# A change to a kernel

A Trainium2 kernel in raw Bass. Each change is traced through the code before it is run; then its result is given, and at the end why.

## The inputs

From the reference program:

~~~python
kernel_name = 'mk_adaln_d1_jaxref_r4_a360af'
_drawn_inputs = setup_inputs
def setup_inputs(seed: int=0):
    np.random.seed(seed)
    _w = jnp.asarray
    def _L0_attn_setup():
        import jax, jax.numpy as jnp
        import numpy as np
        EPS = 1e-15
        HEAD_DIM = 32
        PAD_VAL = 1.0
        key = jax.random.key(seed)
        k1, k2, k3, k4 = jax.random.split(key, 4)
        B, N, C = (2, 1024, 512)
        s = 1.0 / np.sqrt(C).astype(np.float32)
        x = jax.random.normal(k1, (B, N, C), jnp.float32)
        w_qkv = jax.random.normal(k2, (3 * C, C), jnp.float32) * s
        w_proj = jax.random.normal(k3, (C, C), jnp.float32) * s
        b_proj = jax.random.normal(k4, (C,), jnp.float32) * 0.01
        return {'x': x, 'w_qkv': w_qkv, 'w_proj': w_proj, 'b_proj': b_proj}
    _L0_attn_in = _L0_attn_setup()
    def _L0_ffn_setup():
        import jax, jax.numpy as jnp
        import numpy as np
        E = 8
        K = 2
        DIM = 512
        INTER = 352
        N_SHARED = 2
        STD = 0.02
        key = jax.random.key(seed)
        ks = jax.random.split(key, 9)
        B, S = (2, 512)
        return {'x': jax.random.normal(ks[0], (B, S, DIM), dtype=jnp.float32), 'gate_w': jax.random.normal(ks[1], (E, DIM), dtype=jnp.float32) * STD, 'router_bias': jnp.zeros((E,), dtype=jnp.float32), 'W1': jax.random.normal(ks[2], (E, DIM, INTER), dtype=jnp.float32) * STD, 'W3': jax.random.normal(ks[3], (E, DIM, INTER), dtype=jnp.float32) * STD, 'W2': jax.random.normal(ks[4], (E, INTER, DIM), dtype=jnp.float32) * STD, 'sw1': jax.random.normal(ks[5], (N_SHARED * INTER, DIM), dtype=jnp.float32) * STD, 'sw3': jax.random.normal(ks[6], (N_SHARED * INTER, DIM), dtype=jnp.float32) * STD, 'sw2': jax.random.normal(ks[7], (DIM, N_SHARED * INTER), dtype=jnp.float32) * STD}
    _L0_ffn_in = _L0_ffn_setup()
    _L0_c = _w((lambda *s: np.random.randn(*s).astype(np.float32) * 0.05)(4, 512))
    _L0_wmod = _w((lambda *s: np.random.randn(*s).astype(np.float32) * 0.05)(512, 6 * 512) * 512 ** (-0.5))
    _d = {'L0_attn_x': _L0_attn_in['x'], 'L0_attn_w_qkv': _L0_attn_in['w_qkv'], 'L0_attn_w_proj': _L0_attn_in['w_proj'], 'L0_attn_b_proj': _L0_attn_in['b_proj'], 'L0_ffn_gate_w': _L0_ffn_in['gate_w'], 'L0_ffn_router_bias': _L0_ffn_in['router_bias'], 'L0_ffn_W1': _L0_ffn_in['W1'], 'L0_ffn_W3': _L0_ffn_in['W3'], 'L0_ffn_W2': _L0_ffn_in['W2'], 'L0_ffn_sw1': _L0_ffn_in['sw1'], 'L0_ffn_sw3': _L0_ffn_in['sw3'], 'L0_ffn_sw2': _L0_ffn_in['sw2'], 'L0_c': _L0_c, 'L0_wmod': _L0_wmod}
    _x0 = _d['L0_attn_x']
    _d['L0_attn_x'] = jax.random.normal(jax.random.fold_in(jax.random.key(seed), 1), (4, 1024, 512), dtype=_x0.dtype)
    del _x0
    return _d
def setup_inputs(seed=0):
    import zlib
    import numpy as np
    out = dict(_drawn_inputs(seed))
    spreads = {'L0_ffn_router_bias': (0.0, 0.8)}
    factors = {'L0_attn_w_qkv': 5.444,
     'L0_attn_w_proj': 5.11,
     'L0_attn_b_proj': 8.0,
     'L0_ffn_gate_w': 8.0,
     'L0_ffn_W1': 7.974,
     'L0_ffn_W3': 7.808,
     'L0_ffn_W2': 7.806,
     'L0_ffn_sw1': 4.003,
     'L0_ffn_sw3': 3.918,
     'L0_ffn_sw2': 3.91,
     'L0_c': 2.848,
     'L0_wmod': 2.84}
    for name, (base, spread) in spreads.items():
        noise = np.random.default_rng([zlib.crc32(name.encode()), seed]).standard_normal(out[name].shape)
        drawn = base * np.exp(spread * noise) if base else spread * noise
        out[name] = jnp.asarray(drawn.astype(out[name].dtype))
    for name, factor in factors.items():
        out[name] = (out[name] * factor).astype(out[name].dtype)
    return out
~~~

## The kernel

This version passes the check below. Parts that the changes do not touch are left out, as marked.

~~~python
from contextlib import ExitStack
import concourse.bass as bass
from concourse import mybir
F32 = mybir.dt.float32
F16 = mybir.dt.float16
I32 = mybir.dt.int32
U32 = mybir.dt.uint32
ALU = mybir.AluOpType
ACT = mybir.ActivationFunctionType
AX = mybir.AxisListType
P = 128
B, N, C = 4, 1024, 512
HEAD = 32
T = B * N
TILES = T // P
BT = N // P
KC = C // P
E, TOP = 8, 2
INTER = 352
# ... lines 20 to 27 left out
VKW = P + 4
# ... lines 29 to 31 left out
GAB, SB, CB = range(3)
UP_COLS = KC * 2 * SHARED
SH_COLS = UP_COLS + SH_TILES * C
PIECE = SH_COLS // TILES
LAG = BT + 1
TAIL = LAG + 3
STEPS_PER_SLOT = 2
TAIL_STEPS = STEPS_PER_SLOT * TAIL
CHUNKS = TILES // 2
EARLY_STEPS = SH_TILES * CHUNKS
X_RING, QT_RING, HT_RING, XR_RING, X2_RING, H2T_RING, STAGE_RING, W_RING = 4, 10, 3, 2, 3, 3, 6, 4
G_RING, GB_RING, Y_RING = 4, 3, 3
# ... lines 44 to 48 left out
SPLITS_LAST = {-2: (5,), -1: (7, 8, 9)}
PAIR_RING = 4
TURNS_FROM = TAIL_STEPS + 11
# ... lines 52 to 64 stand in the diff
    if count > 0:
        eng.wait_ge(sem, count)
def ring_use(i, ring):
    return 16 * (i // ring + 1)
def ring_uses(total, j, ring):
    return 16 * len(range(j, total, ring))
# ... lines 71 to 75 left out
def rows_of(dram, i):
    return dram[i * P:(i + 1) * P, :]
# ... lines 78 to 82 left out
        k, which = q // 2, q % 2
# ... lines 84 to 89 left out
def w_turn(q):
    if q < TAIL_STEPS:
        return range(q // 2, q // 2 + 1) if q % 2 else range(0)
# ... lines 93 to 98 stand in the diff
    return q >= SH_TILES and q % SH_TILES == 1
def list_turn(q):
    return range(q - TURNS_FROM, q - TURNS_FROM + 1) if tile(q - TURNS_FROM) else range(0)
def step_width(j):
    return P if j < SH_TILES - 1 else SH_HALF
def sync_program(nc, m, sp):
# ... lines 105 to 143 left out
    def load_rows_f(b):
        at_least(sp, m.h_done, 8 * b - 8)
        for r, src in ((SA, m.mod_d[b, 0:C]), (CA, m.mod_d[b, C:2 * C])):
            sp.dma_start(m.rows_f[:, b % 2, r, :], src.partition_broadcast(P)).then_inc(m.rows_f_loaded[b % 2], 16)
# ... lines 148 to 155 stand in the diff
        at_least(sp, m.wp_lo, p - 1)
        sp.dma_start(m.wp_raw[:, p % 2, :], m.wproj_t[k * P:(k + 1) * P, :]).then_inc(m.wp_loaded[p % 2], 16)
# ... lines 158 to 165 left out
    def shared_step(q):
# ... lines 167 to 169 left out
        if j == 2 and n == 1:
            sp.wait_ge(m.s_gb_loaded, 48)
            sp.dma_start(m.out[T:T + P, :], m.s_gb[:, 0, :]).then_inc(m.spare_stored, 16)
        if j == 4 and n in (BT // 2 + 1, BT + 1):
# ... lines 174 to 180 stand in the diff
        sp.dma_start(m.wmod[:, k, 0:2 * C], m.wmod_d[k * P:(k + 1) * P, 0:2 * C]).then_inc(m.wmod_loaded[k], 16)
    for n in range(KC):
        sp.dma_start(m.stage[:, n, :], m.pieces[n][0]).then_inc(m.stage_loaded[n], 16)
    load_x(1)
    load_x(2)
    for s in range(-3, TILES + TAIL):
        t = s - LAG
# ... lines 188 to 193 stand in the diff
        store_x2(t - 2)
# ... lines 195 to 222 stand in the diff
        turn_h2(t - 2)
        if s == TILES:
# ... lines 225 to 231 stand in the diff
                shared_step(STEPS_PER_SLOT * (s - TILES) + r)
    for q in range(TAIL_STEPS, EARLY_STEPS):
        shared_step(q)
    def turn_g(t):
        if t < SLOT_TILES:
            if t == 2:
                sp.wait_ge(m.up_done, EARLY_STEPS - SH_TILES)
            sp.wait_ge(m.gathered[t % G_RING], ring_use(t, G_RING))
            at_least(sp, m.h3_done, t - G_RING + 1)
            sp.dma_start_transpose(m.xt[t % G_RING][:, :, :], m.g[t % G_RING][:, :]).then_inc(m.xt_loaded[t % G_RING], 16)
# ... lines 242 to 245 left out
def gpsimd_program(nc, m, pool):
# ... lines 247 to 256 left out
    def shift(i):
        if tile(i):
            pool.wait_ge(m.scaled, i + 1)
            at_least(pool, m.h_lo, i - 1)
            pool.tensor_tensor(m.h[:, i % 2, :], m.cen[:, i % 2, :], m.rows_f[:, (i // BT) % 2, SA, :], ALU.add).then_inc(m.h_done, 1)
# ... lines 262 to 265 left out
    def shift2(t):
        if tile(t):
            pool.wait_ge(m.scaled2, t + 1)
            at_least(pool, m.h2_lo, t - 1)
            pool.tensor_tensor(m.h2[:, t % 2, :], m.cen2[:, t % 2, :], m.rows_b[:, (t // BT) % 2, SB, :], ALU.add).then_inc(m.h2_done, 1)
    def add_bias(t):
        if tile(t):
            if t % BT == 0:
                pool.wait_ge(m.rows_b_loaded[(t // BT) % 2], 64 * (t // BT // 2 + 1))
            pool.wait_ge(m.xr_loaded[t % XR_RING], ring_use(t, XR_RING))
            at_least(pool, m.x2_done, t - 1)
            pool.tensor_tensor(m.xg[:, t % 2, :], m.xr[:, t % XR_RING, :], m.rows_b[:, (t // BT) % 2, GAB, :], ALU.add).then_inc(m.xg_done, 1)
# ... lines 278 to 281 left out
    def wp_scale(b, k):
        p = KC * b + k
        if k == 0:
            pool.wait_ge(m.rows_b_loaded[b % 2], 64 * (b // 2 + 1))
        pool.wait_ge(m.wp_loaded[p % 2], ring_use(p, 2))
        pool.tensor_tensor(m.wp_raw[:, p % 2, :], m.wp_raw[:, p % 2, :], m.rows_ga[:, :], ALU.mult).then_inc(m.wp_mul, 1)
    def add_shared(n):
        for u in range(2):
# ... lines 290 to 292 left out
            pool.indirect_dma_start(m.out, bass.IndirectOffsetOnAxis(ap=m.row_no[:, t:t + 1], axis=0), m.s_sum[:, u, :], None,
                                    compute_op=ALU.add).then_inc(m.shared_added[u], 16)
# ... lines 295 to 297 left out
    for s in range(-3, TILES + TAIL):
        t = s - LAG
        if s == 0:
            step(pool.memset(m.ident[:, :], 0.0))
            step(pool.affine_select(out=m.ident[:, :], in_=m.ident[:, :], compare_op=ALU.not_equal, fill=1.0,
# ... lines 303 to 305 left out
        if s == 2:
            step(pool.memset(m.heads[:, :], VK_SCALE))
            step(pool.affine_select(out=m.heads[:, :], in_=m.heads[:, :], compare_op=ALU.is_ge, fill=0.0,
                                    base=0, pattern=[[-HEAD, 4]], channel_multiplier=1))
            step(pool.affine_select(out=m.heads[:, :], in_=m.heads[:, :], compare_op=ALU.is_ge, fill=0.0,
                                    base=HEAD - 1, pattern=[[HEAD, 4]], channel_multiplier=-1))
            step(pool.tensor_copy(m.head_mask[:, :].rearrange("p (h e) -> p h e", h=4),
                                  m.heads[:, :].unsqueeze(2).to_broadcast([P, 4, HEAD])))
        shift(s + 2)
# ... lines 315 to 327 stand in the diff
            for q in range(STEPS_PER_SLOT * (s - TILES), STEPS_PER_SLOT * (s - TILES + 1)):
                if add_due(q):
# ... lines 330 to 344 left out
    pool.tensor_copy(m.values[:, :, :, 0], m.token_no[:, :].unsqueeze(1).to_broadcast([P, TOP, TILES])).then_inc(m.r_consts, 1)
    pool.iota(m.spare_row[:, :], [[1, 1]], base=T, channel_multiplier=1, allow_small_or_imprecise_dtypes=True).then_inc(m.r_consts, 1)
    def gather(t):
        if t < SLOT_TILES:
            r = t % G_RING
            at_least(pool, m.xt_loaded[r], 16 * (t // G_RING))
            pool.indirect_dma_start(m.g[r][:, :], None, m.h2_d,
                                    bass.IndirectOffsetOnAxis(ap=m.slot_token[:, t:t + 1], axis=0)).then_inc(m.gathered[r], 16)
# ... lines 353 to 358 left out
    def scatter(t):
        pool.wait_ge(m.ey_ready, t + 1)
        at_least(pool, m.scattered, 16 * t)
        pool.indirect_dma_start(m.out, bass.IndirectOffsetOnAxis(ap=m.slot_row[:, t:t + 1], axis=0), m.y[:, t % Y_RING, :], None,
                                compute_op=ALU.add).then_inc(m.scattered, 16)
    for q in range(TAIL_STEPS, EARLY_STEPS):
# ... lines 365 to 368 left out
    gather(0)
    gather(1)
    pool.wait_ge(m.s_t1_done, 3 * BT)
    gather_gate(0)
    pool.wait_ge(m.at_lo, EARLY_STEPS)
    gather(2)
# ... lines 375 to 387 stand in the diff
    def stats(i):
        if tile(i):
# ... lines 390 to 395 left out
            v.tensor_scalar(m.rstd[:, i % 4, :], m.mv[:, i % 4, 1:2], LN_EPS, None, ALU.add).then_inc(m.stat, 1)
    def centre(i):
        if tile(i):
# ... lines 399 to 402 left out
            v.scalar_tensor_tensor(out=m.cen[:, i % 2, :], in0=m.xb[:, i % X_RING, :], scalar=m.mv[:, i % 4, 0:1],
                                   in1=m.rows_f[:, (i // BT) % 2, CA, :], op0=ALU.subtract, op1=ALU.mult).then_inc(m.cen_done, 1)
# ... lines 405 to 423 left out
    def key_value_sums(b):
# ... lines 425 to 428 left out
        for j in range(2):
            v.tensor_tensor(m.vk_tmp[:, 2 * j:2 * j + 2, 0:P], m.ps_vk[j][:, :, 0:P],
                            m.head_mask[:, :].unsqueeze(1).to_broadcast([P, 2, P]), ALU.mult).then_inc(m.vk_part, 1)
            v.tensor_tensor(m.vk_tmp[:, 2 * j:2 * j + 2, P:VKW], m.heads[:, :].unsqueeze(1).to_broadcast([P, 2, 4]),
                            m.ps_vk[j][:, :, P:P + 1].to_broadcast([P, 2, 4]), ALU.mult).then_inc(m.vk_part, 1)
# ... lines 434 to 436 left out
    def sh_low(i):
        if tile(i):
            v.wait_ge(m.s_hi, i + 1)
            cols = slice(i * PIECE, (i + 1) * PIECE)
            v.scalar_tensor_tensor(out=m.sh[:, 1, cols], in0=m.sstage[:, i % 2, :], scalar=SCALE, in1=m.sh[:, 0, cols],
                                   op0=ALU.mult, op1=ALU.subtract).then_inc(m.s_lo, 1)
# ... lines 443 to 473 left out
    def centre2(t):
        if tile(t):
            if t % BT == 0:
                v.wait_ge(m.rows_b_loaded[(t // BT) % 2], 64 * (t // BT // 2 + 1))
            v.wait_ge(m.stat2, 3 * t + 2)
            at_least(v, m.h2_done, t - 1)
            v.scalar_tensor_tensor(out=m.cen2[:, t % 2, :], in0=m.x2[:, t % X2_RING, :], scalar=m.mv2[:, t % 2, 0:1],
                                   in1=m.rows_b[:, (t // BT) % 2, CB, :], op0=ALU.subtract, op1=ALU.mult).then_inc(m.cen2_done, 1)
# ... lines 482 to 485 left out
    def wp_low(b, k):
        p = KC * b + k
        v.wait_ge(m.wp_hi, p + 1)
        v.scalar_tensor_tensor(out=m.wproj[:, b % 2, k, 1, :], in0=m.wp_raw[:, p % 2, :], scalar=SCALE, in1=m.wproj[:, b % 2, k, 0, :],
                               op0=ALU.mult, op1=ALU.subtract).then_inc(m.wp_lo, 1)
    def split_low(n):
        dst = m.pieces[n][1]
        v.wait_ge(m.stage_hi, n + 1)
        v.scalar_tensor_tensor(out=dst[:, 1, :], in0=m.stage[:, n % STAGE_RING, :], scalar=SCALE, in1=dst[:, 0, :],
                               op0=ALU.mult, op1=ALU.subtract).then_inc(m.stage_lo, 1)
    def multiply(q):
        n, j = q // SH_TILES, q % SH_TILES
        v.wait_ge(m.silu, q + 1)
        if j < SH_TILES - 1:
            v.scalar_tensor_tensor(out=m.s_act[:, q % 2, :], in0=m.ps_h[j % 3][:, 1, :], scalar=1.0 / SCALE,
                                   in1=m.s_act[:, q % 2, :], op0=ALU.mult, op1=ALU.mult).then_inc(m.act_done, 1)
        else:
            v.wait_ge(m.h3c_done, n + 1)
            v.tensor_tensor(m.s_act[0:SH_HALF, q % 2, :], m.s_h3c[0:SH_HALF, :], m.s_act[0:SH_HALF, q % 2, :], ALU.mult).then_inc(m.act_done, 1)
# ... lines 505 to 513 left out
    def add(n):
        for u in range(2):
            i, t = 2 * n + u, 2 * n + u
            v.wait_ge(m.sy_done, i + 1)
            if n == 0:
                v.wait_ge(m.s_gb_loaded, 48)
            if n in (BT, BT + BT // 2):
                v.wait_ge(m.s_gb_loaded, 64 if n == BT else 80)
            at_least(v, m.shared_added[u], 16 * n)
            v.scalar_tensor_tensor(out=m.s_sum[:, u, :], in0=m.ps_sy[u][:, 0:C], scalar=1.0 / SCALE, in1=m.s_gb[:, (t // BT) % 2, :],
                                   op0=ALU.mult, op1=ALU.mult).then_inc(m.s_t1_done, 1)
    def w_low(p):
        _, dst, rows, cols = w_piece(m, p)
        v.wait_ge(m.w_hi, p + 1)
        v.scalar_tensor_tensor(out=dst[:, 1, :], in0=m.w_stage[0:rows, p % W_RING, 0:cols], scalar=SCALE, in1=dst[:, 0, :],
                               op0=ALU.mult, op1=ALU.subtract).then_inc(m.w_lo, 1)
    mod_steps = 0
    def mod_step(instruction):
        nonlocal mod_steps
# ... lines 533 to 550 stand in the diff
            v.wait_ge(m.silu_done, 1)
            for k in range(KC):
                v.tensor_copy(m.sct_rep[:, k, :], m.sct[:, k, 0:1].to_broadcast([P, P])).then_inc(m.rep_done, 1)
        if s == -2:
            v.wait_ge(m.bc_done, 2)
            v.tensor_scalar(m.rows_f[:, 0, CA, :], m.ps_o[:, 1, :], 1.0, None, ALU.add).then_inc(m.row0_done, 1)
            v.wait_ge(m.row0_done, 2)
# ... lines 558 to 568 left out
        if s == 1:
            v.wait_ge(m.stage_hi, len(m.pieces) + 1)
            v.scalar_tensor_tensor(out=m.gate[:, :, E:2 * E], in0=m.gstage[:, :, :], scalar=SCALE, in1=m.gate[:, :, 0:E],
                                   op0=ALU.mult, op1=ALU.subtract).then_inc(m.stage_lo, 1)
# ... lines 573 to 585 left out
        if s == 0:
            v.wait_ge(m.mod_done, 2)
            v.tensor_scalar(m.mod[:, C:2 * C], m.ps_o[0:B, 0, :], 1.0, None, ALU.add).then_inc(m.mod_copied, 1)
        if s < TILES:
            divide(t)
        if s >= TILES:
            multiply(q + 1)
            low(q)
            if add_due(q + 1):
                add((q + 1) // SH_TILES - 1)
        residual(t - 1)
        stats2(t - 1)
        if 0 < s <= TILES and s % BT == 0:
# ... lines 599 to 612 stand in the diff
    steps = 0
    def step(instruction):
        nonlocal steps
# ... lines 616 to 618 left out
    def sum_logits():
        v.wait_ge(m.l_ready, TILES)
        v.tensor_tensor(m.logits[:, :, 0:E], m.logits[:, :, 0:E], m.logits[:, :, E:2 * E], ALU.add).then_inc(m.logits_ready, 1)
# ... lines 622 to 637 left out
    def pick_second():
        pick(1)
        v.tensor_tensor(m.both[:, :, :], m.choice[:, 0, :, :], m.choice[:, 1, :, :], ALU.add).then_inc(m.both_ready, 1)
# ... lines 641 to 751 left out
def scalar_program(nc, m, act):
# ... lines 753 to 804 left out
    def wp_high(b, k):
        p = KC * b + k
        act.wait_ge(m.wp_mul, p + 1)
        if k == 0:
            at_least(act, m.y_done, 8 * b - 8)
        act.activation(m.wproj[:, b % 2, k, 0, :], m.wp_raw[:, p % 2, :], ACT.Copy, scale=SCALE).then_inc(m.wp_hi, 1)
# ... lines 811 to 838 left out
    def w_load(p):
        if p < E * WP:
            at_least(act, m.w_lo, p - W_RING + 1)
            src, _, rows, cols = w_piece(m, p)
            act.dma_start(m.w_stage[0:rows, p % W_RING, 0:cols], src).then_inc(m.w_loaded[p % W_RING], 16)
# ... lines 844 to 849 left out
    def w_high(p):
        _, dst, rows, cols = w_piece(m, p)
# ... lines 852 to 858 left out
        act.activation(dst[:, 0, :], staged, ACT.Copy, scale=SCALE).then_inc(m.w_hi, 1)
# ... lines 860 to 863 left out
    act.wait_ge(m.c_loaded, 16)
    act.activation(m.sct[:, :, :], m.ct[:, :, :], ACT.Silu).then_inc(m.silu_done, 1)
    act.wait_ge(m.wmod_loaded[KC - 1], 16)
# ... lines 867 to 870 left out
    for s in range(-3, TILES + TAIL):
        t = s - LAG
        if s == -2:
            act.wait_ge(m.bc_done, 1)
            act.activation(m.rows_f[:, 0, SA, :], m.ps_o[:, 0, :], ACT.Copy).then_inc(m.row0_done, 1)
# ... lines 876 to 884 left out
        if s == 1:
            act.wait_ge(m.c_loaded, 48)
            act.activation(m.gate[:, :, 0:E], m.gstage[:, :, :], ACT.Copy, scale=SCALE).then_inc(m.stage_hi, 1)
# ... lines 888 to 891 left out
        for n in SPLITS_LAST.get(s, ()):
# ... lines 893 to 895 left out
        if s == -2:
            load_stage(STAGE_RING + 2)
            load_stage(STAGE_RING + 3)
        v_high(s)
# ... lines 900 to 906 stand in the diff
        if 0 <= s <= 1:
            for k in range(KC):
                cols = slice((2 + 2 * s) * C, (4 + 2 * s) * C)
                act.dma_start(m.wmod[:, k, cols], m.wmod_d[k * P:(k + 1) * P, cols]).then_inc(m.wmod_loaded[k], 16)
# ... lines 911 to 926 stand in the diff
        if s >= TILES:
            q = STEPS_PER_SLOT * (s - TILES)
# ... lines 929 to 957 left out
    def e_high(t):
        act.wait_ge(m.at_done, t + 1)
        at_least(act, m.ey_done, t - 1)
        act.activation(m.at[:, t % 2, 0, :, :], m.ps_a[:, :, :], ACT.Copy).then_inc(m.e_at_hi, 1)
# ... lines 962 to 966 left out
def tensor_program(nc, m, pe):
    def project_k(i):
        if tile(i):
# ... lines 970 to 973 left out
            for k in range(KC):
                mm = split_matmul(nc, m.ps_k[:, :], (m.ht[:, i % HT_RING, k, :], m.ht[:, i % HT_RING, KC + k, :]),
                                  (m.wqkv[:, k, 0, C:2 * C], m.wqkv[:, k, 1, C:2 * C]), k == 0, k == KC - 1)
            mm.then_inc(m.k_done, 1)
    def project_v(i):
        if tile(i):
# ... lines 980 to 982 left out
            for k in range(KC):
                mm = split_matmul(nc, m.ps_v[:, :], (m.ht[:, i % HT_RING, k, :], m.ht[:, i % HT_RING, KC + k, :]),
                                  (m.wqkv[:, k, 0, 2 * C:3 * C], m.wqkv[:, k, 1, 2 * C:3 * C]), k == 0, k == KC - 1)
            mm.then_inc(m.v_done, 1)
    def project_q(i):
        if tile(i):
# ... lines 989 to 991 left out
            for g in range(GRP):
                for k in range(KC):
                    mm = split_matmul(nc, m.ps_q[:, g, :], (m.wqkv[:, k, 0, g * P:(g + 1) * P], m.wqkv[:, k, 1, g * P:(g + 1) * P]),
                                      (m.ht[:, i % HT_RING, k, :], m.ht[:, i % HT_RING, KC + k, :]), k == 0, k == KC - 1)
            mm.then_inc(m.q_done, 1)
    def sum_keys_values(i):
        if tile(i):
# ... lines 999 to 1005 left out
            for g in range(GRP):
                cols = slice(g * P, (g + 1) * P)
# ... lines 1008 to 1012 left out
                mm = nc.tensor.matmul(out, kl, vh, start=False, stop=c == BT - 1, skip_group_check=True)
            mm.then_inc(m.vk_done, 1)
    def attend(t):
        if tile(t):
# ... lines 1017 to 1021 left out
            for g in range(GRP):
                mm = split_matmul(nc, m.ps_o[:, g // 2, (g % 2) * VKW:(g % 2 + 1) * VKW], (m.qt[:, t % QT_RING, 0, g, :], m.qt[:, t % QT_RING, 1, g, :]),
                                  (m.vk[:, b % 2, 0, g, :], m.vk[:, b % 2, 1, g, :]), True, True)
            mm.then_inc(m.o_done, 1)
    def project_out(t):
        if tile(t):
# ... lines 1028 to 1031 left out
            for k in range(KC):
                mm = split_matmul(nc, m.ps_y[:, :], (m.ot[:, t % 2, k, :], m.ot[:, t % 2, KC + k, :]),
                                  (m.wproj[:, b % 2, k, 0, :], m.wproj[:, b % 2, k, 1, :]), k == 0, k == KC - 1)
            mm.then_inc(m.y_done, 1)
    def logits(t):
        if tile(t):
# ... lines 1038 to 1040 left out
            for k in range(KC):
                nc.tensor.matmul(m.ps_l[:, :], m.h2t[:, t % H2T_RING, k, :], m.gate[:, k, :], start=k == 0, stop=False, skip_group_check=True)
                mm = nc.tensor.matmul(m.ps_l[:, 0:E], m.h2t[:, t % H2T_RING, KC + k, :], m.gate[:, k, 0:E], start=False, stop=k == KC - 1, skip_group_check=True)
# ... lines 1044 to 1066 stand in the diff
            pe.wait_ge(m.s_ht_loaded[n % 2], 2 * ring_use(n, 2))
        at_least(pe, m.act_done, q - 2)
        if q == 2:
            pe.wait_ge(m.q_lo, TILES)
        for part in range(2 if j < SH_TILES - 1 else 1):
            for k in range(KC):
                lo = k * 2 * SHARED + (2 * j + part) * P
                mm = split_matmul(nc, m.ps_h[j % 3][:, part, :].rearrange("p (t n) -> p t n", t=2),
                                  (m.sh[:, 0, lo:lo + P], m.sh[:, 1, lo:lo + P]),
                                  (m.s_ht[:, n % 2, :, k, :], m.s_ht[:, n % 2, :, KC + k, :]), k == 0, k == KC - 1)
        mm.then_inc(m.up_done, 1)
# ... lines 1078 to 1096 left out
    for k in range(KC):
        pe.wait_ge(m.wmod_loaded[k], 16)
        for r in (0, 1):
            mm = nc.tensor.matmul(m.ps_o[:, r, :], m.sct_rep[:, k, :], m.wmod[:, k, r * C:(r + 1) * C], start=k == 0, stop=k == KC - 1)
            if k == KC - 1:
                mm.then_inc(m.bc_done, 1)
    modulate(0)
    pe.wait_ge(m.row0_done, 2)
    modulate(1)
    for s in range(TILES + TAIL):
# ... lines 1107 to 1114 left out
            down(q // SH_TILES - 1)
        project_q(s)
# ... lines 1117 to 1126 stand in the diff
                down((q + 1) // SH_TILES - 1)
            project_out(t - 1)
# ... lines 1129 to 1135 stand in the diff
                nc.tensor.matmul(m.ps_r[:, part, :], lhs[:, :], m.both[:, :, :].rearrange("p t e -> p (t e)"),
# ... lines 1137 to 1143 stand in the diff
                                 m.tile_is[:, t % PAIR_RING, k, :, :].rearrange("p t n -> p (t n)"),
                                 start=t == 0 and k == 0, stop=t == TILES - 1 and k == TOP - 1, skip_group_check=True).then_inc(m.pair_used, 1)
    def expert_of(t):
        return pe.value_load(m.eid[0:1, t:t + 1], min_val=0, max_val=E - 1)
    def e_up(t):
        expert = expert_of(t)
        pe.wait_ge(m.xt_loaded[t % G_RING], ring_use(t, G_RING))
        for which, ps, done in ((0, m.ps_h1, m.h1_done), (1, m.ps_h3, m.h3_done)):
            at_least(pe, m.e_act, t)
            cols = slice(which * INTER, (which + 1) * INTER)
            for k in range(KC):
                mm = split_matmul(nc, ps[:, 0:INTER], (m.xt[t % G_RING][:, k, :], m.xt[t % G_RING][:, KC + k, :]),
                                  (m.w13[:, bass.ds(expert, 1), k, 0, cols].rearrange("p o n -> p (o n)"),
                                   m.w13[:, bass.ds(expert, 1), k, 1, cols].rearrange("p o n -> p (o n)")), k == 0, k == KC - 1)
            mm.then_inc(done, 1)
    def e_turn(t):
        pe.wait_ge(m.e_act, t + 1)
        at_least(pe, m.e_at_lo, t)
        for k in range(IT):
            mm = nc.tensor.transpose(m.ps_a[:, k, :], m.a[:, t % 2, k * P:(k + 1) * P], m.ident[:, :])
        mm.then_inc(m.at_done, 1)
    def e_down(t):
# ... lines 1166 to 1168 left out
        for k in range(IT):
            w = min(P, INTER - k * P)
            mm = split_matmul(nc, m.ps_ey[:, 0:C], (m.at[0:w, t % 2, 0, k, :], m.at[0:w, t % 2, 1, k, :]),
                              (m.w2[0:w, bass.ds(expert, 1), k, 0, :].rearrange("p o n -> p (o n)"),
                               m.w2[0:w, bass.ds(expert, 1), k, 1, :].rearrange("p o n -> p (o n)")), k == 0, k == IT - 1)
        mm.then_inc(m.ey_done, 1)
# ... lines 1175 to 1188 left out
def place_buffers(nc, m):
    def region(start, end):
        at = start
        def sb(name, shape, dt):
            nonlocal at
            size = 4
            for n in shape[1:]:
                size = size * n
            size = size if dt != F16 else size // 2
            t = nc.alloc_sbuf_tensor_at(name, shape, dt, offset=at)
            at += (size + 31) // 32 * 32
            assert at <= end, (name, at, end)
            return t
# ... lines 1202 to 1211 left out
    sb = region(FIRST, KEPT)
    m.ident = sb("ident", [P, P], F32)
# ... lines 1214 to 1227 left out
    m.sct = sb("sct", [P, KC, B], F32)
# ... lines 1229 to 1236 left out
    sb = region(SHARED_AT, BACK_AT)
# ... lines 1238 to 1247 left out
    sb = region(BACK_AT, END)
# ... lines 1249 to 1254 left out
    m.rows_ga = sb("rows_ga", [P, C], F32)
# ... lines 1256 to 1263 left out
    m.ol = sb("ol", [P, 2, 2, C], F16)
    m.ot = sb("ot", [P, 2, 2 * KC, P], F16)
# ... lines 1266 to 1277 stand in the diff
    m.s_ht = sb("s_ht", [P, 2, 2, 2 * KC, P], F16)
    m.s_gb = sb("s_gb", [P, 2, C], F32)
# ... lines 1280 to 1283 left out
    sb = region(W_STAGE_AT, W_AT)
    m.w_stage = sb("w_stage", [P, W_RING, C], F32)
    sb = region(W_AT, W_END)
# ... lines 1287 to 1289 left out
    sb = region(NAMES_AT, W_END)
# ... lines 1291 to 1294 left out
    m.before = sb("before", [P, P], F16)
# ... lines 1296 to 1321 left out
    sb = region(NAMES_AT, W_END)
# ... lines 1323 to 1326 left out
    sb = region(NAMES_AT + 2 * TILES * E * 4, W_END)
# ... lines 1328 to 1331 left out
    m.g = [(first, first, second, second)[j](f"g{j}", [P, 2 * C], F16) for j in range(G_RING)]
    m.xt = [(first, first, third, third)[j](f"xt{j}", [P, 2 * KC, P], F16) for j in range(G_RING)]
    m.gbr = [region(at, at + 2048)(f"gbr{j}", [P, C], F32) for j, at in enumerate((GATE_AT, ACT_AT, T1_AT))]
    m.y = region(AT_AT, AT_AT + 6144)("y", [P, Y_RING, C], F32)
    sb = region(W_END, END)
    m.a = sb("a", [P, 2, IT * P], F32)
    m.at = sb("at", [P, 2, 2, IT, P], F16)
def name_semaphores(m, sem):
    def ring(name, n):
        return [sem(f"{name}{j}") for j in range(n)]
    m.c_loaded, m.silu_done, m.rep_done, m.bc_done = sem("c_loaded"), sem("silu_done"), sem("rep_done"), sem("bc_done")
    m.row0_done = sem("row0_done")
    m.wmod_loaded, m.stage_loaded = ring("wmod_loaded", KC), ring("stage_loaded", STAGE_RING)
    m.stage_hi, m.stage_lo = sem("stage_hi"), sem("stage_lo")
    m.mod_done, m.mod_copied, m.mod_step, m.mod_stored = sem("mod_done"), sem("mod_copied"), sem("mod_step"), sem("mod_stored")
    m.consts = sem("consts")
    m.x_loaded, m.s_loaded, m.ht_loaded = ring("x_loaded", X_RING), ring("s_loaded", 2), ring("ht_loaded", HT_RING)
    m.rows_f_loaded, m.rows_b_loaded, m.wp_loaded = ring("rows_f_loaded", 2), ring("rows_b_loaded", 2), ring("wp_loaded", 2)
# ... lines 1350 to 1355 left out
    m.xr_loaded, m.ot_loaded, m.h2t_loaded = ring("xr_loaded", XR_RING), ring("ot_loaded", 2), ring("h2t_loaded", H2T_RING)
    m.x2_stored, m.hl2_stored, m.h2t_stored = ring("x2_stored", X2_RING), ring("hl2_stored", 2), ring("h2t_stored", H2T_RING)
# ... lines 1358 to 1362 left out
    m.s_gb_loaded, m.up_done, m.silu, m.h3c_done = sem("s_gb_loaded"), sem("up_done"), sem("silu"), sem("h3c_done")
# ... lines 1364 to 1368 left out
    m.w_loaded, m.w_hi, m.w_lo = ring("w_loaded", W_RING), sem("w_hi"), sem("w_lo")
    m.gathered, m.xt_loaded, m.gbr_loaded = ring("gathered", G_RING), ring("xt_loaded", G_RING), ring("gbr_loaded", GB_RING)
# ... lines 1371 to 1374 left out
def adaln_block(nc, x, wqkv_t, wproj_t, b_proj, gate_t, router_bias, w1_d, w3_d, w2_d, sh_flat, c_t, wmod_d, out):
    m = Parts()
    m.x, m.wqkv_t, m.wproj_t, m.b_proj, m.gate_t, m.router_bias = x, wqkv_t, wproj_t, b_proj, gate_t, router_bias
    m.w1_d, m.w3_d, m.w2_d, m.sh_flat, m.c_t, m.wmod_d, m.out = w1_d, w3_d, w2_d, sh_flat, c_t, wmod_d, out
# ... lines 1379 to 1385 stand in the diff
        def ps(name, shape):
            return ctx.enter_context(nc.psum_tensor(name, shape, F32))
        bank_k, bank_v, bank_q = ps("ps_kh", [P, C]), ps("ps_vh", [P, C]), ps("ps_qh", [P, C])
        bank_s = [ps(f"ps_vs{j}", [P, C]) for j in range(2)]
        bank_o, bank_y = ps("ps_o", [P, 2, C]), ps("ps_y", [P, C])
        m.ps_k, m.ps_v, m.ps_q = bank_k, bank_v, bank_q[:, :].rearrange("p (g n) -> p g n", g=GRP)
# ... lines 1392 to 1400 stand in the diff
        m.ps_list = bank_o[:, 1, 0:LISTED * SLOT_TILES].rearrange("p (t n) -> p t n", n=LISTED)
        m.ps_h1, m.ps_h3 = bank_o[:, 0, :], bank_o[:, 1, :]
        m.ps_a = bank_y[:, 0:IT * P].rearrange("p (k n) -> p k n", k=IT)
# ... lines 1404 to 1421 left out
def kernel(L0_attn_x, L0_attn_w_qkv, L0_attn_w_proj, L0_attn_b_proj, L0_ffn_gate_w, L0_ffn_router_bias, L0_ffn_W1,
           L0_ffn_W3, L0_ffn_W2, L0_ffn_sw1, L0_ffn_sw3, L0_ffn_sw2, L0_c, L0_wmod):
    import numpy as np
    import concourse.bacc as bacc
    from concourse.bass_utils import run_bass_kernel_spmd as run
    def t(a):
        return np.ascontiguousarray(np.asarray(a).T)
    sw1, sw3, sw2 = t(L0_ffn_sw1), t(L0_ffn_sw3), t(L0_ffn_sw2)
    turns = [w[:, j * P:(j + 1) * P] for j in range(SH_TILES) for w in (sw1, sw3)]
    up = np.concatenate(turns, axis=1).reshape(KC, P, 2 * SHARED).transpose(1, 0, 2).reshape(P, -1)
    down = np.zeros((SH_TILES * P, C), sw2.dtype)
    down[:SHARED] = sw2
    down[SHARED:] = sw2[5 * P:]
# ... lines 1435 to 1441 stand in the diff
        "wmod_d": np.ascontiguousarray(L0_wmod),
    }
# ... lines 1444 to 1448 left out
    return r.results[0]["out_0"][0:T].reshape(B, N, C)
~~~

## The check

Each version is built for the chip and then run in the instruction-level simulator with its race detector on. The run must end, and the outputs must be finite and agree with the reference within bounds. A version can fail by a data race, a semaphore race, a deadlock, NaN or inf, wrong values, a read of memory that it has not written, or a refusal by the build. The simulator fills memory that was never written with NaN and refuses most reads of bytes that still belong to an earlier tile.

## Change 1, to the kernel above

~~~diff
--- before.py
+++ after.py
@@ -52,13 +52,12 @@
 LISTED = 3
 PICKED = 4
 BIG = 1e30
-LIST_STEP = TURNS_FROM + TILES + 1
+LIST_STEP = TURNS_FROM + TILES + 2
 LAST_PIECES = 6
 SHARED_PIECES = (E - 1) * WP
 TAIL_PIECES = TAIL
 VK_OPS = 6
-GA, GB, SHIFT, GAIN, GAB_ROW = range(5)
-MOD_ROWS = 5
+MODS = 6
 class Parts:
     pass
 def at_least(eng, sem, count):
@@ -93,6 +92,11 @@
     if q < EARLY_STEPS - LAST_PIECES:
         return spread(TAIL_PIECES, E * WP, q - TAIL_STEPS, EARLY_STEPS - LAST_PIECES - TAIL_STEPS)
     return range(0)
+def wp_turn(s):
+    b, k = (s - 5) // BT, (s - 5) % BT
+    if BT < s <= TILES and k < KC:
+        return ((b, k),) if b else ()
+    return ((0, 0),) if s == 7 else ((0, 1),) if s == 8 else ((0, 2), (0, 3)) if s == 9 else ()
 def down_due(q):
     return q >= SH_TILES and q % SH_TILES == 0
 def add_due(q):
@@ -148,8 +152,8 @@
     def load_rows_b(b):
         at_least(sp, m.h2_done, 8 * b - 8)
         at_least(sp, m.wp_mul, KC * b)
-        sp.dma_start(m.rows_ga[:, :], m.mod2_d[GA, b, :].partition_broadcast(P)).then_inc(m.rows_b_loaded[b % 2], 16)
-        for r, src in ((GAB, m.mod2_d[GAB_ROW, b, :]), (SB, m.mod2_d[SHIFT, b, :]), (CB, m.mod2_d[GAIN, b, :])):
+        sp.dma_start(m.rows_ga[:, :], m.mod_d[b, 2 * C:3 * C].partition_broadcast(P)).then_inc(m.rows_b_loaded[b % 2], 16)
+        for r, src in ((GAB, m.gab_d[b, :]), (SB, m.mod_d[b, 3 * C:4 * C]), (CB, m.mod_d[b, 4 * C:5 * C])):
             sp.dma_start(m.rows_b[:, b % 2, r, :], src.partition_broadcast(P)).then_inc(m.rows_b_loaded[b % 2], 16)
     def load_wp(b, k):
         p = KC * b + k
@@ -174,7 +178,7 @@
             b = n // (BT // 2) + 1
             sp.wait_ge(m.s_t1_done, BT * (b - 1))
             sp.wait_ge(m.spare_stored, 16)
-            sp.dma_start(m.s_gb[:, b % 2, :], m.mod2_d[GB, b, :].partition_broadcast(P)).then_inc(m.s_gb_loaded, 16)
+            sp.dma_start(m.s_gb[:, b % 2, :], m.mod_d[b, 5 * C:6 * C].partition_broadcast(P)).then_inc(m.s_gb_loaded, 16)
     sp.dma_start(m.ct[:, :, :], m.c_t.rearrange("(k p) b -> p k b", p=P)).then_inc(m.c_loaded, 16)
     load_x(0)
     for k in range(KC):
@@ -188,6 +192,9 @@
         if s >= -1:
             load_x(s + 4)
         load_sh(s)
+        for b, k in wp_turn(s + 1):
+            if s > 6:
+                load_wp(b, k)
         if s == TILES - 1:
             sp.wait_ge(m.ht_loaded[(TILES - 1) % HT_RING], ring_use(TILES - 1, HT_RING))
             load_h(0)
@@ -195,28 +202,24 @@
         store_h2t(t - 3)
         if s == 1:
             sp.wait_ge(m.mod_copied, 2)
-            sp.dma_start(m.mod_d[:, :], m.mod[:, :]).then_inc(m.mod_stored, 16)
+            sp.dma_start(m.mod_d[:, 0:2 * C], m.mod[:, 0:2 * C]).then_inc(m.mod_stored, 16)
             sp.wait_ge(m.mod_stored, 16)
         if s == 6:
-            sp.wait_ge(m.mod_copied, 3)
-            sp.dma_start(m.mod2_d.rearrange("j b (k n) -> (j b k) n", k=KC), m.modr[:, :]).then_inc(m.mod_stored, 16)
-            sp.dma_start(m.gb_d.rearrange("b (k n) -> (b k) n", k=KC), m.modr[GB * B * KC:(GB + 1) * B * KC, :]).then_inc(m.mod_stored, 16)
-            sp.wait_ge(m.mod_stored, 48)
+            sp.wait_ge(m.mod_step, 12)
+            sp.dma_start(m.mod_d[:, 2 * C:6 * C], m.mod[:, 2 * C:6 * C]).then_inc(m.mod_stored, 16)
+            sp.dma_start(m.gab_d, m.gate_tmp[:, 0:C]).then_inc(m.mod_stored, 16)
+            sp.dma_start(m.gb_d, m.mod[:, 5 * C:6 * C]).then_inc(m.mod_stored, 16)
+            sp.wait_ge(m.mod_stored, 64)
             sp.wait_ge(m.stage_lo, len(m.pieces) + 1)
             load_rows_b(0)
             load_xr(0)
+            for k in (0, 1):
+                load_wp(0, k)
         turn_h(s + 2)
         if s < TILES and s % BT == 2 and s // BT + 1 < B:
             load_rows_f(s // BT + 1)
         if BT < s < TILES and s % BT == 4:
             load_rows_b(s // BT)
-        if 7 <= s <= 8:
-            for k in (0, 1) if s == 7 else (2, 3):
-                load_wp(0, k)
-        if BT < s < TILES + BT and s % BT in (5, 6, 7) and s < TILES:
-            load_wp(s // BT, s % BT - 5)
-        if BT < s < TILES + BT and s % BT == 0:
-            load_wp(s // BT - 1, 3) if s // BT - 1 >= 1 else None
         if s >= LAG:
             load_xr(t + 1)
         turn_o(t)
@@ -225,7 +228,7 @@
             sp.wait_ge(m.cen_done, TILES)
             sp.wait_ge(m.h_done, TILES)
             for b in range(2):
-                sp.dma_start(m.s_gb[:, b, :], m.mod2_d[GB, b, :].partition_broadcast(P)).then_inc(m.s_gb_loaded, 16)
+                sp.dma_start(m.s_gb[:, b, :], m.mod_d[b, 5 * C:6 * C].partition_broadcast(P)).then_inc(m.s_gb_loaded, 16)
             sp.dma_start(m.bias[:, :], m.router_bias.partition_broadcast(P)).then_inc(m.s_gb_loaded, 16)
         if s >= TILES:
             for r in range(STEPS_PER_SLOT):
@@ -315,13 +318,8 @@
         shift2(t - 2)
         deviation(s + 3)
         add_bias(t)
-        if 7 <= s <= 8:
-            for k in (0, 1) if s == 7 else (2, 3):
-                wp_scale(0, k)
-        if BT < s < TILES and s % BT in (5, 6, 7):
-            wp_scale(s // BT, s % BT - 5)
-        if BT < s <= TILES and s % BT == 0 and s // BT - 1 >= 1:
-            wp_scale(s // BT - 1, 3)
+        for b, k in wp_turn(s):
+            wp_scale(b, k)
         o_low(t)
         deviation2(t - 1)
         if s >= TILES:
@@ -375,13 +373,14 @@
     gather(3)
     gather_gate(1)
     gather_gate(2)
+    gather(4)
     add_shared(CHUNKS - 1)
     pool.wait_ge(m.spare_stored, 16)
     for j in range(2):
         pool.wait_ge(m.shared_added[j], 16 * CHUNKS)
     for t in range(SLOT_TILES):
         scatter(t)
-        gather(t + G_RING)
+        gather(t + G_RING + 1)
         gather_gate(t + GB_RING)
     pool.wait_ge(m.scattered, 16 * SLOT_TILES)
 def vector_program(nc, m, v):
@@ -533,18 +532,13 @@
         mod_steps += 1
         instruction.then_inc(m.mod_step, 1)
         v.wait_ge(m.mod_step, mod_steps)
-    def finish_modulation():
-        v.wait_ge(m.mod_done, 3)
-        v.wait_ge(m.c_loaded, 48)
-        gates, sgn, mag = m.ps_modt[:, GA:GB + 1, :, :], m.sgn2[:, :, :, :], m.mag2[:, :, :, :]
-        mod_step(v.tensor_scalar(sgn, gates, 0.0, 2.0, ALU.is_ge, ALU.mult))
+    def clamp(j):
+        mag, sgn, g = m.gate_tmp[:, 0:C], m.gate_tmp[:, C:2 * C], m.mod[:, j * C:(j + 1) * C]
+        mod_step(v.tensor_scalar(sgn, g, 0.0, 2.0, ALU.is_ge, ALU.mult))
         mod_step(v.tensor_scalar(sgn, sgn, -1.0, None, ALU.add))
-        mod_step(v.tensor_tensor(mag, gates, sgn, ALU.mult))
+        mod_step(v.tensor_tensor(mag, g, sgn, ALU.mult))
         mod_step(v.tensor_scalar(mag, mag, 0.25, None, ALU.max))
-        mod_step(v.tensor_tensor(m.modt[:, GA:GB + 1, :, :], mag, sgn, ALU.mult))
-        mod_step(v.tensor_tensor(m.modt[:, GAB_ROW, :, :], m.modt[:, GA, :, :], m.bproj[:, :].unsqueeze(1).to_broadcast([P, B, KC]), ALU.mult))
-        mod_step(v.tensor_copy(m.modt[:, SHIFT, :, :], m.ps_modt[:, SHIFT, :, :]))
-        mod_step(v.tensor_scalar(m.modt[:, GAIN, :, :], m.ps_modt[:, GAIN, :, :], 1.0, None, ALU.add))
+        mod_step(v.tensor_tensor(g, mag, sgn, ALU.mult))
     for s in range(-3, TILES + TAIL):
         t = s - LAG
         if s == -3:
@@ -599,14 +593,21 @@
             vk_low(s // BT - 1)
         sh_low(s)
         if s == 4:
-            finish_modulation()
-        if 7 <= s <= 8:
-            for k in (0, 1) if s == 7 else (2, 3):
-                wp_low(0, k)
-        if BT < s < TILES and s % BT in (5, 6, 7):
-            wp_low(s // BT, s % BT - 5)
-        if BT < s <= TILES and s % BT == 0 and s // BT - 1 >= 1:
-            wp_low(s // BT - 1, 3)
+            v.wait_ge(m.mod_copied, 3)
+            clamp(2)
+            v.wait_ge(m.c_loaded, 48)
+            mod_step(v.tensor_tensor(m.gate_tmp[:, 0:C], m.mod[:, 2 * C:3 * C], m.bproj[:, :], ALU.mult))
+        if s == 5:
+            v.wait_ge(m.mod_copied, MODS)
+            mod_step(v.tensor_scalar(m.mod[:, 4 * C:5 * C], m.mod[:, 4 * C:5 * C], 1.0, None, ALU.add))
+            sgn, mag, g = m.gate_tmp[:, C:2 * C], m.mag2[:, :], m.mod[:, 5 * C:6 * C]
+            mod_step(v.tensor_scalar(sgn, g, 0.0, 2.0, ALU.is_ge, ALU.mult))
+            mod_step(v.tensor_scalar(sgn, sgn, -1.0, None, ALU.add))
+            mod_step(v.tensor_tensor(mag, g, sgn, ALU.mult))
+            mod_step(v.tensor_scalar(mag, mag, 0.25, None, ALU.max))
+            mod_step(v.tensor_tensor(g, mag, sgn, ALU.mult))
+        for b, k in wp_turn(s):
+            wp_low(b, k)
         if s >= TILES:
             for p in (*w_turn(q), *w_turn(q + 1)):
                 w_low(p)
@@ -900,7 +901,7 @@
         if 0 < s <= TILES and s % BT == 0:
             vk_high(s // BT - 1)
         if s == 0:
-            act.dma_start(m.bproj[:, :], m.b_proj).then_inc(m.c_loaded, 16)
+            act.dma_start(m.bproj[:, :], m.b_proj.partition_broadcast(B)).then_inc(m.c_loaded, 16)
             act.dma_start(m.gstage[:, :, :], m.gate_t.rearrange("(k p) e -> p k e", p=P)).then_inc(m.c_loaded, 16)
             act.wait_ge(m.mod_done, 1)
             act.activation(m.mod[:, 0:C], m.ps_y[0:B, :], ACT.Copy).then_inc(m.mod_copied, 1)
@@ -911,16 +912,11 @@
         if s < TILES:
             o_high(t)
         sh_high(s)
-        if s == 5:
-            act.wait_ge(m.mod_done, 4)
-            act.activation(m.modr[:, :], m.ps_modr[:, :], ACT.Copy).then_inc(m.mod_copied, 1)
-        if 7 <= s <= 8:
-            for k in (0, 1) if s == 7 else (2, 3):
-                wp_high(0, k)
-        if BT < s < TILES and s % BT in (5, 6, 7):
-            wp_high(s // BT, s % BT - 5)
-        if BT < s <= TILES and s % BT == 0 and s // BT - 1 >= 1:
-            wp_high(s // BT - 1, 3)
+        for j in m.mod_slots.get(s, ()):
+            act.wait_ge(m.mod_done, j + 1)
+            act.activation(m.mod[:, j * C:(j + 1) * C], m.ps_mod[j], ACT.Copy).then_inc(m.mod_copied, 1)
+        for b, k in wp_turn(s):
+            wp_high(b, k)
         if s == TILES:
             for p in range(W_RING - 1):
                 w_load(p)
@@ -1044,23 +1040,9 @@
             mm.then_inc(m.l_done, 1)
     def modulate(j):
         for k in range(KC):
-            pe.wait_ge(m.wmod_loaded[k], 16)
+            pe.wait_ge(m.wmod_loaded[k], 16 * (j // 2 + 1))
             mm = nc.tensor.matmul(m.ps_mod[j], m.sct[:, k, :], m.wmod[:, k, j * C:(j + 1) * C], start=k == 0, stop=k == KC - 1)
         mm.then_inc(m.mod_done, 1)
-    def modulate_turned():
-        pe.wait_ge(m.row0_done, 2)
-        pe.wait_ge(m.mod_copied, 2)
-        for k in range(KC):
-            pe.wait_ge(m.wmod_loaded[k], 48)
-        for row, j in ((GA, 2), (GB, 5), (SHIFT, 3), (GAIN, 4)):
-            for c in range(KC):
-                for k in range(KC):
-                    at = j * C + c * P
-                    mm = nc.tensor.matmul(m.ps_modt[:, row, :, c], m.wmod[:, k, at:at + P], m.sct[:, k, :], start=k == 0, stop=k == KC - 1)
-        mm.then_inc(m.mod_done, 1)
-    def turn_modulation():
-        pe.wait_ge(m.mod_step, 8)
-        nc.tensor.transpose(m.ps_modr[:, :], m.modt[:, :, :, :].rearrange("p j b k -> p (j b k)"), m.ident[:, :]).then_inc(m.mod_done, 1)
     def up(q):
         n, j = q // SH_TILES, q % SH_TILES
         if j == 0:
@@ -1117,10 +1099,14 @@
         if s < TILES:
             project_out(t - 1)
         sum_keys_values(s)
-        if s == 3:
-            modulate_turned()
-        if s == 4:
-            turn_modulation()
+        for j in m.mod_slots.get(s, ()):
+            if j == 2:
+                pe.wait_ge(m.row0_done, 2)
+            if j == 3:
+                pe.wait_ge(m.mod_copied, 2)
+            if j >= 4:
+                pe.wait_ge(m.mod_copied, j - 1)
+            modulate(j)
         if s >= TILES:
             up(q + 1)
             if down_due(q + 1):
@@ -1129,7 +1115,7 @@
         logits(t - 3)
     for q in range(TAIL_STEPS, EARLY_STEPS):
         up(q)
-        if q == TAIL_STEPS + 5:
+        if q == TAIL_STEPS + 6:
             pe.wait_ge(m.both_ready, 1)
             pe.wait_ge(m.r_consts, 5)
             for part, lhs in ((0, m.before), (1, m.ones)):
@@ -1137,7 +1123,7 @@
                                  start=True, stop=True).then_inc(m.ranks_done, 1)
         if down_due(q):
             down(q // SH_TILES - 1)
-        for t in list_turn(q - 1):
+        for t in list_turn(q - 2):
             for k in range(TOP):
                 pe.wait_ge(m.pair_ready, (1 + TOP) * t + 2 + k)
                 nc.tensor.matmul(m.ps_list.rearrange("p t n -> p (t n)"), m.lane_is[:, t % PAIR_RING, k, :],
@@ -1266,12 +1252,10 @@
     sb = region(BACK_AT + QT_RING * 2 * GRP * P * 2 + 2 * 2 * GRP * VKW * 2 + 2 * PIECE * 4, END)
     m.wmod = sb("wmod", [P, KC, 6 * C], F32)
     m.stage = sb("stage", [P, STAGE_RING, C], F32)
-    m.mod = sb("mod", [B, 2 * C], F32)
-    m.modt = sb("modt", [P, MOD_ROWS, B, KC], F32)
-    m.modr = sb("modr", [MOD_ROWS * B * KC, P], F32)
-    m.sgn2 = sb("sgn2", [P, 2, B, KC], F32)
-    m.mag2 = sb("mag2", [P, 2, B, KC], F32)
-    m.bproj = sb("bproj", [P, KC], F32)
+    m.mod = sb("mod", [B, 6 * C], F32)
+    m.gate_tmp = sb("gate_tmp", [B, 2 * C], F32)
+    m.mag2 = sb("mag2", [B, C], F32)
+    m.bproj = sb("bproj", [B, C], F32)
     m.gstage = sb("gstage", [P, KC, E], F32)
     m.sct_rep = region(BACK_AT + (QT_RING - 1) * 2 * GRP * P * 2, END)("sct_rep", [P, KC, P], F32)
     sb = region(SHARED_AT, W_STAGE_AT)
@@ -1379,7 +1363,7 @@
     def dram(name, shape, dt):
         return nc.dram_tensor(name, shape, dt).ap()
     m.h2_d, m.h2t_d = dram("h2_d", (T, 2 * C), F16), dram("h2t_d", (TILES, P, 2 * C), F16)
-    m.mod_d, m.mod2_d, m.gb_d = dram("mod_d", (B, 2 * C), F32), dram("mod2_d", (MOD_ROWS, B, C), F32), dram("gb_d", (B, C), F32)
+    m.mod_d, m.gab_d, m.gb_d = dram("mod_d", (B, 6 * C), F32), dram("gab_d", (B, C), F32), dram("gb_d", (B, C), F32)
     with ExitStack() as ctx:
         name_semaphores(m, lambda name: ctx.enter_context(nc.semaphore(name)))
         place_buffers(nc, m)
@@ -1392,9 +1376,8 @@
         m.ps_vk = [bank_s[j][:, 0:2 * (P + 1)].rearrange("p (g n) -> p g n", g=2) for j in range(2)]
         m.ps_o, m.ps_y = bank_o, bank_y
         m.ps_l = bank_o[:, 1, 2 * VKW:2 * VKW + 2 * E]
-        m.ps_mod = [bank_y[0:B, :], bank_o[0:B, 0, :]]
-        m.ps_modt = bank_o[:, 0, 0:4 * B * KC].rearrange("p (j b k) -> p j b k", j=4, b=B)
-        m.ps_modr = bank_o[0:MOD_ROWS * B * KC, 1, 0:P]
+        m.ps_mod = [bank_y[0:B, :], bank_o[0:B, 0, :], bank_o[0:B, 1, :], bank_y[0:B, :], bank_o[0:B, 0, :], bank_o[0:B, 1, :]]
+        m.mod_slots = {3: (2, 3), 4: (4, 5)}
         m.ps_h = [b[:, :].rearrange("p (s n) -> p s n", s=2) for b in (bank_k, bank_v, bank_q)]
         m.ps_sy = bank_s
         m.ps_r = bank_o[:, 0, :].rearrange("p (s n) -> p s n", s=2)
@@ -1435,7 +1418,7 @@
     down = down.reshape(SH_TILES, P, C).transpose(1, 0, 2).reshape(P, -1)
     arrays = {
         "x": np.ascontiguousarray(L0_attn_x).reshape(T, C), "wqkv_t": t(L0_attn_w_qkv), "wproj_t": t(L0_attn_w_proj),
-        "b_proj": t(np.asarray(L0_attn_b_proj).reshape(KC, P)), "gate_t": t(L0_ffn_gate_w),
+        "b_proj": np.ascontiguousarray(L0_attn_b_proj), "gate_t": t(L0_ffn_gate_w),
         "router_bias": np.ascontiguousarray(L0_ffn_router_bias), "w1_d": np.ascontiguousarray(L0_ffn_W1),
         "w3_d": np.ascontiguousarray(L0_ffn_W3), "w2_d": np.ascontiguousarray(L0_ffn_W2),
         "sh_flat": np.ascontiguousarray(np.concatenate([up, down], axis=1)), "c_t": t(L0_c),
~~~

### Trace

1. The hunks in order.
- Constants: `LIST_STEP` grows by 1; the row names go and `MODS = 6` comes.
- `wp_turn(s)`: one schedule of (b, k) for the loads, scales and splits of `wp_raw`.
- `load_rows_b` and the `s_gb` loads read `mod_d` and `gab_d` instead of `mod2_d`.
- SP loop: `load_wp` follows `wp_turn(s + 1)` under `if s > 6`, and two loads move to `s == 6`; the stores of `mod` and `gate_tmp` wait on `mod_step` 12 and `mod_stored` 64.
- Pool: `wp_scale` by `wp_turn(s)`; `gather(4)` early, then `gather(t + G_RING + 1)`.
- Vector: `clamp(2)` and the bias product at s=4, six operations at s=5, `wp_low` by `wp_turn`.
- Scalar: `b_proj` broadcast to B rows, copies of `ps_mod[j]`, `wp_high` by `wp_turn`.
- PE: `modulate(j)` for j=2..5 waits `16 * (j // 2 + 1)`; ranks and list matmuls come one step later.
- Buffers: `mod`, `gate_tmp`, `mag2`, `bproj` on B partitions; DRAM `mod_d` is wider; `ps_mod` has six entries in `bank_y` and `bank_o`.

2. Does `wp_turn` visit every piece once? BT=8, TILES=32, KC=4. s=7 gives (0,0). s=8 gives (0,1), since `BT < s` is false. At s=9, k is 4, so the last line gives (0,2),(0,3). s=10..12 give nothing. s=13..16 give (1,0)..(1,3), 21..24 give b=2, and 29..32 give b=3. Pool, Scalar and Vector all call it with s, so each handles 16 pieces once, in order of p.

3. Are the modulation counts right? `clamp(2)` makes 5 steps and the bias product a sixth; s=5 adds 1+5. The total is 12, as `sp.wait_ge(m.mod_step, 12)` asks. `mod_stored` gets 16, then three stores: 64. The shift at `3 * C:4 * C` is only copied, and slot order puts its copy before j=4 and 5, hence under `v.wait_ge(m.mod_copied, MODS)`. That wait precedes steps 7 to 12, so SP sees all four pieces. `gab_d` reads `gate_tmp[:, 0:C]`, which s=5 leaves alone because it uses the upper half and `mag2`.

4. Could `mod_copied` 2 be met by the copy of j=2 instead of Vector's s=0 operation? PE reaches j=2 at s=3 after `project_k(3)`. SP issues `turn_h(3)` at s=1, after its own wait for 2. The wait lines of `project_k` are left out, but its operand `m.ht[:, i % HT_RING...]` comes by that path. That dependency orders the two on the printed structure.

5. PSUM banks: j=2 takes `bank_o[:, 1]` after `row0_done` 2; j=3 takes `bank_y` after `mod_copied` 2, which covers the copy of j=0. j=4 waits 3, though `bank_o[:, 0]` was last read by Vector at s=0, which count 2 already covers. j=5 waits 4, past the copy of j=2. `project_out` and `attend` start from s=9 and later. All outputs are 512 fp32 columns, one bank, and the Scalar and Vector operands are legal.

6. Does `wmod_loaded[k]` at 32 name one DMA? Scalar issues columns 2C:4C at s=0 and 4C:6C at s=1, both adding 16 to `wmod_loaded[k]`. No printed line makes Scalar wait for the first before issuing the second. The removed `modulate_turned` waited for 48, all three. The Trainium skill's DMA page says that two DMAs in flight on one semaphore can fill a count between them, and that completion is not FIFO per issuing engine. So PE's wait for 32 at s=3 is exposed if the third DMA overlaps the second. In time, two slots separate the issues from PE's read, and a model that completes one queue in order would not see it. This is a possible semaphore race.

7. Does SP load each piece once? At s=6, `for k in (0, 1): load_wp(0, k)` issues p=0 and p=1. At s=7 the earlier loop evaluates `wp_turn(8)` = (0,1), and `if s > 6` is true, so `load_wp(0, 1)` runs again. Its guard is `at_least(sp, m.wp_lo, p - 1)` with p=1: count 0, no wait. The guard stops only s=6. At s=8, `wp_turn(9)` loads p=2 and p=3; later trips s=12..15 and so on load each piece once.

8. What does the second load meet? It writes `m.wp_raw[:, 1, :]`, the bytes the first DMA writes, with no wait on `wp_loaded[1]` on SP. Pool at s=8 waits `ring_use(1, 2)` = 16 and multiplies slot 1 in place. Count 16 can come with the first load alone, so Pool's read and write are unordered with the second DMA's write. Scalar's `wp_high` and Vector's `wp_low` read slot 1 after `wp_mul` 2, equally unordered with it.

9. The surplus persists. `wp_loaded[1]` reaches 32 after the two copies of p=1. For p=3 Pool waits `ring_use(3, 2)` = 32, which no longer needs the load of p=3. Its multiply can run while that DMA writes slot 1. p=5 waits 48, already supplied by p=3, and so on through p=15. No wait is short of increments, so nothing hangs here.

10. Remaining places. `gather(4)` reuses slot 0 after `xt_loaded[0]` 16, which `turn_g(0)` supplies; `turn_g(2)` needs `up_done` and `gathered[2]`, which the earlier `gather(2)` supplies, and no printed cycle comes from it. The loop then gathers 5, 6 and on, with no gap. Ranks at `TAIL_STEPS + 6`, `list_turn(q - 2)` and `LIST_STEP` all shift by one; the uses of `LIST_STEP` are left out. The B-partition buffers grow by about 15 KiB per partition; END and offsets are left out, so no total can be formed.

11. Ranking. The double load of p=1 is fixed by the schedule, and its write has no order against Pool's in-place multiply or against the first DMA. The shared count in step 6 comes earlier but depends on whether one queue's DMAs are taken as completing in order; if they are not, a semaphore report could come first. The forecast is a data race on `wp_raw` slot 1, with a semaphore race as the main alternative.

Verdict before the run: it fails with a data race (chance of passing: 4 in 100).

### Result

The version failed with a semaphore race.

~~~text
SemaphoreRace: PE (I-8664) waits for semaphore $105 wmod_loaded0 >= 32, which can be met by Activation (I-6029) (incremented it to 32) and also by Activation (I-6049) (incremented it to 48): on hardware the wait may pass after either.
~~~

## Trying a fix

Step 6 found this: `wmod_loaded0` at 32 is Activation's s=0 load, at 48 its s=1 load, and PE in `modulate` counts only the first. For j of 2 or more the wait needs all three, 48. Steps 7 to 9's second load of p=1 needs `s > 7`.

~~~diff
--- before.py
+++ after.py
@@ -194,5 +194,5 @@
         load_sh(s)
         for b, k in wp_turn(s + 1):
-            if s > 6:
+            if s > 7:
                 load_wp(b, k)
         if s == TILES - 1:
@@ -1041,5 +1041,5 @@
     def modulate(j):
         for k in range(KC):
-            pe.wait_ge(m.wmod_loaded[k], 16 * (j // 2 + 1))
+            pe.wait_ge(m.wmod_loaded[k], 16 if j < 2 else 48)
             mm = nc.tensor.matmul(m.ps_mod[j], m.sct[:, k, :], m.wmod[:, k, j * C:(j + 1) * C], start=k == 0, stop=k == KC - 1)
         mm.then_inc(m.mod_done, 1)
~~~

With 48 no increment is left uncounted, and both Scalar loads are issued before slot 3, so PE cannot starve. With `s > 7` each of the 16 pieces is loaded once. SP at s=8 now waits for `wp_lo` 2 from Vector's s=8; its operands were issued earlier, so no printed cycle appears. The left-out users of `LIST_STEP`, the delayed ranks and the larger buffers remain the risk of a hidden second fault. Chance of passing: 82 in 100.

The patched version passed the check.

The run confirms that the patched version passes, not run on a chip. It cures the reported fault with more order than needed: `modulate(2)` and `modulate(3)` also wait for columns 4C:6C, giving up that overlap. No run tested the wait for 48 alone, with `s > 6` kept, so the double load is unproven as a second fault. The forecast says that SP at s=8 "now waits for `wp_lo` 2"; the failing version already had that wait for p=3.

## Why change 1 failed

For DMAs in flight on one semaphore, a wait for at least a count is safe only if each increment that it does not count is ordered after the wait or after the increments that it counted. Neither holds for the load of 4C:6C against a wait for 32. No printed line makes Scalar wait for its s=0 load before it issues the s=1 load.

The Trainium skill's DMA page gives the reason: a later DMA's engine completions can fill a shared count before the earlier DMA has landed, and completion is not FIFO per issuing engine. Before the change the wait for the full total, 48, protected these lines. On a chip PE could multiply `wmod` columns that have not fully landed; the two slots in between make that less likely but do not exclude it (not run).

The trace in hindsight. Step 6 found the reported pair, with the right counts and rule. Step 11 then ranked it below the double load because it "depends on whether one queue's DMAs are taken as completing in order". The page cited in step 6 had already settled that. PE's s=3 wait also comes before anything at s=7. Step 6's two slots of distance are time, not order.

Steps 7 to 9 hold as arithmetic: `load_wp(0, 1)` is issued at s=6 and again at s=7. Step 8 filed the effect as a data race only. Two unordered +16 on `wp_loaded[1]` against Pool's wait for 16 have the same form as the reported fault, so that place likely also breaks the semaphore rule (not run).

The patched version lacks the double load: with `s > 7` the s=7 trip loads nothing, p=0 and p=1 come from s=6, and p=2 and p=3 from s=8.

To carry over. When a change replaces a wait for a semaphore's full total by a wait for an intermediate multiple of 16, check that the completion of each later DMA on that semaphore is ordered after that wait, or after the completions that it counts, for example because its issuer waits for the earlier DMA first; slots of distance and a shared queue do not order them.
